# A change to a kernel

A Trainium2 kernel in Tile. Each change is traced through the code before it is run; then its result is given, and at the end why.

## The kernel

This version passes the check below. Parts that the changes do not touch are left out, as marked.

~~~python
from contextlib import ExitStack
from itertools import chain, islice
import concourse.bass as bass
import concourse.tile as tile
from concourse import mybir
from concourse.masks import make_identity
from concourse._compat import with_exitstack
F32 = mybir.dt.float32
BF16 = mybir.dt.bfloat16
F16 = mybir.dt.float16
F32R = mybir.dt.float32r
U8 = mybir.dt.uint8
I32 = mybir.dt.int32
AF = mybir.ActivationFunctionType
ALU = mybir.AluOpType
AX = mybir.AxisListType
PSUM = bass.MemoryType.PSUM
DRAM = bass.MemoryType.DRAM
P = 128
N = 6250
D = 512
DC = D // P
NT = -(-N // P)
NP = NT * P
NTAIL = N - (NT - 1) * P
# ... lines 26 to 28 left out
H = 8
F = 1408
FC = F // P
NX = 16
CAP = int(1.2 * N / NX)
SLOTS = 512
EPS = 1e-5
GROUP = 8
SB = SLOTS // P
GE = 16
NG = NT + 1
NE = NG * GE
TW = 2 * H
TSCALE = 2.0 ** 8
XSCALE = 2.0 ** 11
X0SCALE = 2.0 ** 8
WSCALE = 2.0 ** 14
HSCALE = 2.0 ** -3
BIG = 1.5 * 2.0 ** 23
NL = 13
QC = 4
NQ = P * QC * NL
HALF = (4, 5, 6, 7, 12, 13, 14, 15)
PRODUCT = (HALF + (0, 1),)
# ... lines 53 to 63 stand in the diff
    return NTAIL if t == NT - 1 else P
def edges(t):
    return ETAIL if t == ET - 1 else P
def group(i):
    return (i + 8) // GE
def tiles_of(g):
    return list(range(max(0, GE * g - 8), min(GE * g + 8, ET)))
def base(i):
    return min(max(8 * i - 64, 0), N + P - 1 - (N - 1) % P - P)
def offset(i):
    return base(i) - P * (group(i) - 1)
@with_exitstack
def fast_kernel(
    ctx: ExitStack,
    tc: tile.TileContext,
    src_i, dst_i, src_r,
# ... lines 80 to 82 left out
    alpha, gw_t, gb,
    sw_t, sb, ew_t, eb,
    out,
):
    nc = tc.nc
    vec, act, pe, pool, sp = nc.vector, nc.scalar, nc.tensor, nc.gpsimd, nc.sync
    const = ctx.enter_context(tc.tile_pool(name="const", bufs=1))
    dram = ctx.enter_context(tc.tile_pool(name="dram", bufs=1, space=DRAM))
# ... lines 91 to 95 left out
    xs_d = dram.tile([NP, D], F32, name="xs_d")
    hi_d = dram.tile([2, ET - 1, P], F16, name="hi_d")
    moe_d = dram.tile([NP, 2 * D], F32, name="moe_d")
    ident = const.tile([P, P], F32, name="ident")
    make_identity(nc, ident)
    ident_h = const.tile([P, P], F16, name="ident_h")
    vec.tensor_copy(ident_h, ident)
    iota_f = const.tile([P, 2 * P], F32, name="iota_f")
    pool.iota(iota_f, pattern=[[1, 2 * P]], base=0, channel_multiplier=0,
              allow_small_or_imprecise_dtypes=True)
    zeros = const.tile([P, D], F16, name="zeros")
    vec.memset(zeros, 0.0)
    dw = const.tile([P, NE], F16, name="dw")
    vec.memset(dw, -1.0)
    iota_w = const.tile([P, P, 4], F16, name="iota_w")
    vec.tensor_copy(iota_w, iota_f[:, :P].rearrange("p (w o) -> p w o", o=1).to_broadcast([P, P, 4]))
    dinv = const.tile([P, NT], F32, name="dinv")
    cinv = const.tile([P, NT], F32, name="cinv")
    sf = const.tile([P, NT], F32, name="sf")
    vec.memset(sf[:, NT - 1:], 0.0)
    act.dma_start(sf[:, :NT - 1], sf_m)
    act.dma_start(sf[:NTAIL, NT - 1:], sf_t)
    def zero_psum(ap):
        pe.matmul(ap, zeros[:, :ap.shape[0]], zeros[:, :ap.free_size()], start=True, stop=True)
    def rsqrt(pl, o, v):
# ... lines 121 to 133 stand in the diff
        k = len(srcs)
        ag = pl.tile([P, k, 2], F32, name=f"ln_ag{k}")
        for j, s in enumerate(srcs):
            st = pl.tile([P, 6], F32, name="ln_st", bufs=4)
            vec.bn_stats(st, s)
            vec.bn_aggr(ag[:, j, :], st)
        mv = pl.tile([P, 3, k], F32, name=f"ln_mv{k}")
        vec.tensor_scalar(mv[:, 0, :], ag[:, :, 1], EPS, None, op0=ALU.add)
        rsqrt(pl, mv[:, 1, :], mv[:, 0, :])
        vec.scalar_tensor_tensor(mv[:, 2, :], ag[:, :, 0], -1.0, mv[:, 1, :], op0=ALU.mult, op1=ALU.mult)
        return mv
    def ln_apply(o, s, mv, j):
        act.activation(o, s, AF.Identity, scale=mv[:, 1, j:j + 1], bias=mv[:, 2, j:j + 1])
    def transpose4(ps, s, name="tp", bufs=1):
        tp = ps.tile([P, DC, P], F32, name=name, bufs=bufs)
        for c in range(DC):
            pe.transpose(tp[:, c, :], s[:, c * P:(c + 1) * P], ident)
        return tp
    def col(v, shape):
        return v.rearrange("p (t o) -> p t o", o=1).to_broadcast(shape)
    def split3(pl, o, v, shape, name):
        for s in range(3):
            vec.tensor_copy(o[:, :, s, :], v)
            if s < 2:
                vec.tensor_tensor(v, v, o[:, :, s, :], op=ALU.subtract)
    def split2(o, v, scale):
        vec.tensor_scalar(o[:, :, 0, :], v, scale, None, op0=ALU.mult)
        vec.scalar_tensor_tensor(o[:, :, 1, :], v, scale, o[:, :, 0, :], op0=ALU.mult, op1=ALU.subtract)
    def one_hots(pl, g, bufs):
        o = pl.tile([P, 4, P, 4], F16, name="oh", bufs=bufs)
        vec.tensor_tensor(o, iota_w.rearrange("p (o w) k -> p o w k", o=1).to_broadcast([P, 4, P, 4]),
                          dw[:, g * GE:(g + 1) * GE].rearrange("p (a o k) -> p a o k", o=1, k=4).to_broadcast([P, 4, P, 4]),
                          op=ALU.is_equal)
        return o
    pidx = const.tile([P, QC], F32, name="pidx")
# ... lines 169 to 175 stand in the diff
                     table.rearrange("(c p l) w -> p c (l w)", p=P, l=NL))
        def ask_products(g):
            batches = []
            for i in tiles_of(g):
                if which(i):
                    if batches and batches[-1][-1] == i - 1 and len(batches[-1]) < nb:
                        batches[-1].append(i)
                    else:
                        batches.append([i])
            res = []
            for bt in batches:
                k, i0 = len(bt), bt[0]
                w = k * P
                hr = scratch(0)[:, :nb * P].bitcast(F16).rearrange("p (c e) -> p c e", c=2)
                sp.dma_start(hr[:, :, :w], hi_d[:, i0:i0 + k, :].rearrange("(o c) k e -> o c (k e)", o=1).to_broadcast([P, 2, w]))
                oq = wk.tile([P, QC, nb * P], F16, name="oq")
                vec.tensor_scalar(oq[:, :2, :w], hr[:, :, :w], pidx[:, 0:1], None, op0=ALU.is_equal)
                na = ON_ACT[k > 2]
                for c in range(2, na):
                    vec.tensor_scalar(oq[:, c, :w], hr[:, 0, :w], pidx[:, c:c + 1], None, op0=ALU.is_equal)
                if na < QC:
                    d = scratch(1)[:, :nb * P].bitcast(F16).rearrange("p (c e) -> p c e", c=2)
                    for c in range(na, QC):
                        act.activation(d[:, c - na, :w], hr[:, 0, :w], AF.Abs, bias=npidx[:, c:c + 1])
                    act.activation(oq[:, na:, :w], d[:, :QC - na, :w], AF.Relu, scale=-1.0, bias=1.0)
                pg = bank().rearrange("p (k w) -> p k w", w=P)
                for q in range(k):
                    for c in range(QC):
                        for s in range(2):
                            pe.matmul(pg[:, q, :NL * H].rearrange("p (l h) -> p l h", l=NL),
                                      oq[:, c, q * P:(q + 1) * P], tab[:, c, :, s, :],
                                      start=(c == 0 and s == 0), stop=(c == QC - 1 and s == 1))
                res.append((bt, pg))
            return res
        def take_products(res, msgs):
            n = sum(len(bt) for bt, _ in res)
            if not n:
                return
            m32 = wk.tile([P, most, H], F32, name="m32")[:, :n, :]
            q = 0
            for bt, pg in res:
                k, c = len(bt), bt[0] + 8
                for l in (8, 4, 2, 1):
                    w = min(l, NL - l) * H
                    o = pg[:, :k, :w]
                    if l == 1:
                        o = m32[:, q:q + k, :]
                        act.copy(o, pg[:, :k, :w])
                    vec.copy_predicated(o, col(lo_bit[:, l.bit_length() - 1, c:c + k], [P, k, w]), pg[:, :k, l * H:l * H + w])
                q += k
            m2 = wk.tile([P, most, 2, H], F16, name="m2", bufs=3)[:, :n]
# ... lines 227 to 233 left out
    def gather_group(pl, g, table, which=lambda i: True):
        msg = pl.tile([P, GE, TW], F16, name="msg", bufs=6)
        res = {}
        for j, i in enumerate(tiles_of(g)):
# ... lines 238 to 240 left out
            pool.indirect_dma_start(
                out=msg[:n, j, :], out_offset=None, in_=table[:, :],
                in_offset=bass.IndirectOffsetOnAxis(ap=src_i[:n, i + 8:i + 9], axis=0))
            res[i] = msg[:, j, :]
        return res
    def open_group(ps, g, own):
        acc = ps.tile([TW, 2 * P], F32, name="acc", bufs=2)
# ... lines 248 to 250 left out
                      skip_group_check=True)
        return acc
    def scatter(i, msg, oh, acc):
        n, j, off = edges(i), (i + 8) % GE, offset(i)
        pe.matmul(acc[:, off:off + P], msg[:n], oh[:n, j // 4, :, j % 4], start=False, stop=True,
                  skip_group_check=True)
    wpool = ctx.enter_context(ExitStack())
    wp = wpool.enter_context(tc.tile_pool(name="wp", bufs=1))
    wq = [wp.tile([P, c, n], F16, name=f"w{m}h") for m, (c, n) in enumerate(((DC, F), (DC, F), (FC, D)))]
    wdl = wp.tile([P, FC, D], F16, name="w2l")
    wm = wp.tile([P, 3], F32, name="wm")
    rwm = wp.tile([P, 3], F32, name="rwm")
    sT = wp.tile([P, 2, DC, FC], F32, name="sT")
    gnn = ctx.enter_context(ExitStack())
# ... lines 265 to 271 stand in the diff
        if m not in loaded_w:
            k, n = ((FC, D), (FC, D), (DC, F))[m]
            ws = ws_all[:, :k * n].rearrange("p (k n) -> p k n", n=n)
            sp.dma_start(ws, (wg_n, wu_n, wd_n)[m].rearrange("(k p) n -> p k n", p=P))
            loaded_w[m] = ws
        return loaded_w[m]
    loaded_w = {}
    w1_s = gp.tile([P, DC, H], F32, name="w1_s")
    sp.dma_start(w1_s, w1.rearrange("(c p) h -> p c h", p=P))
    for i, r in enumerate((b1, gamma, beta)):
        act.dma_start(rowc[:, i, :], r.to_broadcast([P, H]))
    XB = [list(range(b, min(b + 4, NT))) for b in range(0, NT, 4)]
    def load_x(pl, blk, name, eng, bufs=None):
        xt = pl.tile([P, 4, D], F32, name=name, bufs=bufs)
# ... lines 286 to 294 left out
    with tc.tile_pool(name="a_ps", bufs=2, space=PSUM) as ps, \
            tc.tile_pool(name="a_x", bufs=4) as xp, \
            tc.tile_pool(name="a_wk", bufs=3) as wk:
        xts = {b: load_x(xp, XB[b], "xt", sp) for b in range(4)}
        sp.dma_start(t2[NP:, :].rearrange("(p r) w -> p (r w)", p=P), zeros[:, :TW * (NQ - NP) // P])
        sp.dma_start(t1[NP:, :].rearrange("(p r) w -> p (r w)", p=P), zeros[:, :TW * (NQ - NP) // P])
        d16 = wk.tile([P, 2, NE], F16, name="d16", bufs=1)
        iota_c = wk.tile([P, 16, 2 * GE], F16, name="iota_c", bufs=1)
        vec.tensor_copy(iota_c, col(iota_f[:, :16], [P, 16, 2 * GE]))
        w13 = wk.tile([P, DC, 3 * H + 1], BF16, name="w13", bufs=1)
        split3(wk, w13[:, :, :3 * H].rearrange("p c (s h) -> p c s h", s=3), w1_s, None, "w1")
        vec.memset(w13[:, :, 3 * H:], 1.0)
        ones_b = wk.tile([P, P], BF16, name="ones_b", bufs=1)
        vec.memset(ones_b, 1.0)
        csum = wk.tile([P, 1, H], F32, name="csum", bufs=1)
# ... lines 310 to 314 left out
        def pattern(name, per):
            t = wk.tile([P, NG, GE], I32, name=name, bufs=1)
            pool.iota(t, pattern=[[per, NG], [0, GE]], base=-per, channel_multiplier=0)
            return t.rearrange("p g j -> p (g j)")[:, A:B]
        ti = wk.tile([P, NE], I32, name="ti", bufs=1)
        tj = wk.tile([P, NE], I32, name="tj", bufs=1)
        bs = wk.tile([P, NE], I32, name="bs", bufs=1)
        pool.iota(bs, pattern=[[8, NE]], base=-P, channel_multiplier=0)
        vec.tensor_scalar(bs, bs, 0, base(ET - 1), op0=ALU.max, op1=ALU.min)
        vec.tensor_tensor(dw[:, A:B], dst_i[:, A:B], bs[:, A:B], op=ALU.subtract)
        vec.tensor_scalar(ti[:, A:B], dst_i[:, A:B], 15, None, op0=ALU.bitwise_and)
        vec.tensor_copy(d16[:, 0, A:B], ti[:, A:B])
        vec.tensor_scalar(tj[:, A:B], dst_i[:, A:B], 4, None, op0=ALU.logical_shift_right)
        vec.tensor_tensor(d16[:, 1, A:B], tj[:, A:B], pattern("pat_8", 8), op=ALU.subtract)
        pc = ps.tile([16, 8 * (NG + 2)], F32, name="pc", bufs=1)
        zero_psum(pc)
        def count(g):
# ... lines 332 to 335 left out
            getattr(nc, eng).tensor_tensor(o[:, :, :, :k], iota_c.rearrange("p w (m k) -> p w m k", m=2)[:, :, :, :k],
                              d16[:, :, a:a + k].rearrange("p (o m) k -> p o m k", o=1).to_broadcast([P, 16, 2, k]),
                              op=ALU.is_equal)
            for j, i in enumerate(ts):
# ... lines 340 to 343 left out
        def degrees():
            dg = wk.tile([16, NP // 16], F32, name="dg", bufs=1)
            vec.tensor_copy(dg, pc[:, 8:8 + NP // 16])
            pd = ps.tile([P, DC, P], F32, name="tp", bufs=3)
# ... lines 348 to 355 left out
            degs.append(dr)
        def roots():
# ... lines 358 to 362 left out
            vec.reciprocal(vr[:, 3, :], vr[:, 2, :])
            pd2 = ps.tile([P, DC, P], F32, name="tp", bufs=3)
# ... lines 365 to 367 left out
            vec.tensor_copy(cinv, pd2[:, 1, :NT])
# ... lines 369 to 371 left out
            vec.tensor_tensor(rd[:, 1, :], vr[:, 2, :], rd[:, 0, :], op=ALU.subtract)
            pool.dma_start(rd_d.rearrange("s (t p) -> t s p", p=P), rd.bitcast(F32))
        def send(a, e):
            k = e - a
            sh = [P, k, H]
# ... lines 377 to 379 left out
            m = wk.tile([P, NT, H], F32, name="m0")[:, :k, :]
            vec.tensor_tensor(m, col(nm[:, a:e], sh), csum.to_broadcast(sh), op=ALU.mult)
# ... lines 382 to 385 left out
            sp.dma_start(t1[a * P:e * P, :].rearrange("(k p) w -> p k w", p=P),
                          hp.rearrange("p k s h -> p k (s h)"))
        spl = getattr(nc, SPLIT_ENGINE)
        def quotient(o, v):
            spl.tensor_scalar(o, v, -float(NL // 2), 1.0 / NL, op0=ALU.add, op1=ALU.mult)
            spl.tensor_scalar(o, o, BIG, None, op0=ALU.add)
            spl.tensor_scalar(o, o, -BIG, None, op0=ALU.add)
        def split_src():
            sr = wk.tile([71, 11 * P], I32, name="sr", bufs=1)
# ... lines 395 to 402 left out
            spl.tensor_scalar(hh2, hh_, -float(P), None, op0=ALU.add)
            pool.dma_start(hi_d[1].rearrange("(q r) e -> q (r e)", q=71), hh2)
            hf = wk.tile([P, NE], F32, name="hf", bufs=1)
            lo_f = wk.tile([P, NE], F32, name="lo_f", bufs=1)
            spl.tensor_copy(lo_f[:, A:B], src_i[:, A:B])
            quotient(hf[:, A:B], lo_f[:, A:B])
            spl.scalar_tensor_tensor(lo_f[:, A:B], hf[:, A:B], -float(NL), lo_f[:, A:B], op0=ALU.mult, op1=ALU.add)
            lo_i = wk.tile([P, NE], U8, name="lo_i", bufs=1)
# ... lines 411 to 414 left out
        for b, blk in enumerate(XB):
# ... lines 416 to 436 left out
            for j, t in enumerate(blk):
                tp = transpose4(ps, xt[:, j, :], bufs=3)
# ... lines 439 to 456 left out
    with tc.tile_pool(name="c_ps", bufs=2, space=PSUM) as ps, \
            tc.tile_pool(name="c_w", bufs=1) as cw, \
            tc.tile_pool(name="c_wk", bufs=3) as wk:
        ones = cw.tile([P, P], F32, name="ones")
# ... lines 461 to 469 left out
        def ternary(o, w, scale):
            k = w.free_size() // P
            ab = wk.tile([P, 4, P], F32, name="q_ab", bufs=2)[:, :k, :]
# ... lines 473 to 490 left out
        def quantize():
# ... lines 492 to 501 left out
            sc = cw.tile([P, DC, FC], F32, name="q_sc")
# ... lines 503 to 557 left out
        for g in range(NG):
            ahead = ask_products(g + 1) if g + 1 < NG else []
            oh = one_hots(wk, g, 3)
# ... lines 561 to 566 left out
            st = wk.tile([TW, 2 * P], F32, name="st", bufs=3)
# ... lines 568 to 589 left out
    fw = ffn.enter_context(tc.tile_pool(name="f_w", bufs=1))
# ... lines 591 to 601 left out
    carry = [None]
    with tc.tile_pool(name="f_ps", bufs=1, space=PSUM) as ps, \
            tc.tile_pool(name="f_x", bufs=3) as xp, \
            tc.tile_pool(name="f_wk", bufs=2) as wk, tc.manual_schedule(engines=MANUAL):
        ask_products, take_products = products(
            wk, lambda: ps.tile([P, 512], F32, name="big", bufs=6), t2, lambda i: i in early, 2,
            max(len(js) for js in EARLY), dst_i.bitcast(F16)[:, :QC * NL * TW], lambda q: wk.tile([P, D], F32, name=("xs", "z")[q]))
        ready = {}
        def conv_steps(wk, ps, blk, first, aT):
# ... lines 611 to 613 left out
            for g in range(first, blk[-1] + 2):
# ... lines 615 to 621 left out
                def end(g=g, box=box):
# ... lines 623 to 630 left out
                    if g < NG - 1:
                        carry[0] = fw.tile([TW, P], F32, name="carry", bufs=2)
                        act.copy(carry[0], acc[:, P:])
                yield lambda g=g: ask_early(g)
                yield lambda g=g: ask_early(g + 1)
                yield start
                for i in tiles_of(g):
                    yield lambda i=i, box=box: scatter(i, msgs.pop(i), box["oh"], box["acc"])
                yield end
        wz = wk.tile([P, D], F32, name="xn")[:KZ]
# ... lines 641 to 663 left out
        def prepare_x(xt, j, t, aT, sx):
# ... lines 665 to 668 left out
            vec.scalar_tensor_tensor(xt[:, j, :], z, sf[:, t:t + 1], xt[:, j, :], op0=ALU.mult, op1=ALU.add,
                                     accum_out=sx[:, j:j + 1])
        def norms(xt, js, sx):
# ... lines 672 to 675 left out
            for q, j in enumerate(js):
                sq = wk.tile([P, D], F32, name="xn")
                act.activation(sq, xt[:, j, :], AF.Square, bias=nm[:, 0, q:q + 1], accum_out=nm[:, 1, q:q + 1])
# ... lines 679 to 682 left out
        def two_parts(xt, mv, j, q):
            xn = wk.tile([P, D], F32, name="xn")
            ln_apply(xn, xt[:, j, :], mv, q)
            row = wk.tile([P, 2, D], F16, name="row")
            act.activation(row[:, 0, :], xn, AF.Copy, scale=XSCALE)
            vec.scalar_tensor_tensor(row[:, 1, :], xn, XSCALE, row[:, 0, :], op0=ALU.mult, op1=ALU.subtract)
            return row.rearrange("p s d -> p (s d)")
        def preparation(bi, first):
            blk = BL[bi]
            aT = aTs[bi % 2]
            n0, n1 = blk[0] * P, (blk[-1] + 1) * P
            for r, q in ((0, 0), (32, 0), (64, 1)):
                act.dma_start(aT[r + TW:r + TW + 1, :len(blk), :].rearrange("p k n -> p (k n)").bitcast(F32), rd_d[q:q + 1, n0:n1])
            xt = load_x(xp, blk, "fx", sp, bufs=3)
# ... lines 697 to 702 left out
            def turn(j):
                sp.dma_start_transpose(xT[:, :, j, :], two_parts(xt, box["mv"], j, j))
            one = [lambda j=j, t=t: prepare_x(xt, j, t, aT, sx) for j, t in enumerate(blk)] + [norm]
            two = [lambda j=j: turn(j) for j in range(k)]
            steps = list(conv_steps(wk, ps, blk, first, aT))
            return box, steps, one, two
        dh, dl = wq[2], wdl
        def unit(f, k, box, hh, hl):
            w = k * P
            fs = slice(f * P, (f + 1) * P)
            p = [ps.tile([P, 4 * P], F32, name="big", bufs=6)[:, :w] for _ in range(2)]
            for c in range(DC):
                for m in range(2):
                    for s, b in enumerate((box["xh"], box["xl"])):
                        pe.matmul(p[m].rearrange("p (k n) -> p k n", k=k), wq[m][:, c, fs], b[:, c, :k, :],
                                  start=(c == 0 and s == 0), stop=True, skip_group_check=True)
                    if c < DC - 1:
                        with tc.high_priority():
                            if m in BY_ACT[c]:
                                act.activation(p[m], p[m], AF.Copy, scale=sr[:, m, c, f:f + 1])
                            else:
                                vec.tensor_scalar(p[m], p[m], sr[:, m, c, f:f + 1], None, op0=ALU.mult)
                    elif m == 0:
                        sg = wk.tile([P, 4 * P], F32, name="sg")[:, :w]
                        act.activation(sg, p[0], AF.Silu, scale=fc[:, 0, f:f + 1])
                    else:
                        h32 = wk.tile([P, 4 * P], F32, name="h32")[:, :w]
                        vec.scalar_tensor_tensor(h32, p[1], fc[:, 1, f:f + 1], sg, op0=ALU.mult, op1=ALU.mult)
                        act.copy(hh[:, f, :w], h32)
                        vec.tensor_tensor(hl[:, f, :w], h32, hh[:, f, :w], op=ALU.subtract)
                    yield
        def finish(blk, xt, js, sx):
# ... lines 735 to 737 left out
            for q, j in enumerate(js):
                t = blk[j]
                sp.dma_start(tab_d[t * P:(t + 1) * P, :], two_parts(xt, mvo, j, q))
                xs = wk.tile([P, D], F32, name="xs")
                act.activation(xs, xt[:, j, :], AF.Identity, scale=rs1[:, q:q + 1], bias=mvo[:, 2, q:q + 1])
                sp.dma_start(xs_d[t * P:(t + 1) * P, :], xs)
        def downward(blk, xt, hh, hl):
            k = len(blk)
            for j in range(k):
                po = ps.tile([P, D], F32, name="big", bufs=6)
                for f in range(FC):
                    for s, (a, b) in enumerate(((hh, dh), (hh, dl), (hl, dh))):
                        pe.matmul(po, a[:, f, j * P:(j + 1) * P], b[:, f, :], start=(f == 0 and s == 0),
                                  stop=(f == FC - 1 and s == 2))
                    if f < FC - 1:
                        yield
# ... lines 754 to 756 left out
                vec.scalar_tensor_tensor(xt[:, j, :], po, fd, xt[:, j, :], op0=ALU.mult, op1=ALU.add,
                                         accum_out=so[:, j % 2:j % 2 + 1])
                if j == js[-1]:
                    finish(blk, xt, js, so)
                yield
        box, steps, one, two = preparation(0, 0)
# ... lines 763 to 765 left out
        with tc.high_priority():
            for step in one + two:
                step()
        down, old = iter(()), iter(())
        for bi, blk in enumerate(BL):
            k = len(blk)
            more = bi + 1 < len(BL)
            if more:
                box2, steps, one, two = preparation(bi + 1, blk[-1] + 2)
                ask(blk[-1] + 9)
            else:
                steps, one, two = [], [], []
# ... lines 778 to 792 left out
            for f in range(FC):
# ... lines 794 to 801 left out
                if f >= f1:
                    for s in one[(f - f1) * 2:(f - f1 + 1) * 2]:
                        s()
                if f >= f2:
                    for s in two[(f - f2) * 2:(f - f2 + 1) * 2]:
                        s()
            for _ in down:
                pass
            for s in chain(work, one[(FC - f1) * 2:], two[(FC - f2) * 2:]):
                s()
            last = (blk, box["x"], hh, hl)
            if more:
                box = box2
        for _ in old:
            pass
        for _ in downward(*last):
            pass
# ... lines 819 to 883 stand in the diff
                for s in range(2):
                    for c in range(DC):
                        pe.matmul(ag[:, c, off:off + P], xg[:n, s * D + c * P:s * D + (c + 1) * P],
# ... lines 887 to 929 stand in the diff
            lg = wk.tile([P, NX], F32, name="lg")
            vec.tensor_reduce(lg, pr[:, :3, :].rearrange("p s e -> p e s"), AX.X, ALU.add)
            vec.scalar_tensor_tensor(lg, lg, 1.0 / XSCALE, sb_s, op0=ALU.mult, op1=ALU.add)
            m = wk.tile([P, 16], F32, name="m")
            mx, best, nmx, tot, prob, pos, nk, lo, blk_, pa0, jj = (m[:, q:q + 1] for q in range(11))
            vec.tensor_reduce(mx, lg, AX.X, ALU.max)
            o0 = wk.tile([P, NX], F32, name="o0")
            vec.scalar_tensor_tensor(o0, lg, mx, rev, op0=ALU.is_equal, op1=ALU.mult)
# ... lines 938 to 952 stand in the diff
            else:
# ... lines 954 to 1037 stand in the diff
    vec, sp = nc.vector, nc.sync
    top = ctx.enter_context(tc.tile_pool(name="top", bufs=1))
    src_i = top.tile([P, NE], I32, name="src_i")
    dst_i = top.tile([P, NE], I32, name="dst_i")
    vec.memset(src_i[:, ET + 7:ET + 8], 0)
    vec.memset(dst_i[:, ET + 7:ET + 8], base(ET - 1))
    nc.scalar.dma_start(dst_i[:, 8:ET + 7], dst_m)
    nc.scalar.dma_start(dst_i[:ETAIL, ET + 7:ET + 8], dst_t)
    nc.scalar.dma_start(src_i[:, 8:ET + 7], src_m)
    nc.scalar.dma_start(src_i[:ETAIL, ET + 7:ET + 8], src_t)
    fast_kernel(tc, src_i, dst_i, src_r, x, sf_m, sf_t, *rest[:6], wg_n, wu_n, wd_n, *rest[9:])
def kernel(**inputs):
    import numpy as np
    import concourse.bacc as bacc
# ... lines 1052 to 1056 left out
    src_m, src_t = columns(i["src"], ET)
    dst_m, dst_t = columns(i["dst"], ET)
    sf_m, sf_t = columns(i["node_vec1"].reshape(-1), NT)
    given = {
        "x": i["x"], "src_m": src_m, "src_t": src_t, "dst_m": dst_m, "dst_t": dst_t,
        "sf_m": sf_m, "sf_t": sf_t, "src_r": i["src"][:(ET - 1) * P],
# ... lines 1063 to 1067 left out
        "alpha": i["L1_gnn_alpha"].reshape(1, 1), "gw_t": i["L1_gnn_W"].T,
        "gb": i["L1_gnn_b"].reshape(1, -1),
        "sw_t": i["L1_ffn_switch_w"].T, "sb": i["L1_ffn_switch_b"].reshape(1, -1),
        "ew_t": i["L1_ffn_expert_w"].transpose(0, 2, 1), "eb": i["L1_ffn_expert_b"],
# ... lines 1072 to 1074 left out
    for name, a in given.items():
        a = np.ascontiguousarray(a)
        arrays[f"in_{name}_dram"] = a
        args.append(nc.dram_tensor(f"in_{name}_dram", a.shape, mybir.dt.from_np(a.dtype),
                                   kind="ExternalInput").ap())
    args.append(nc.dram_tensor("out_0_dram", (N, D), F32, kind="ExternalOutput").ap())
# ... lines 1081 to 1084 left out
~~~

## The check

Each version is built for the chip and then run in the instruction-level simulator with its race detector on. The run must end, and the outputs must be finite and agree with the reference within bounds. A version can fail by a data race, a semaphore race, a deadlock, NaN or inf, wrong values, a read of memory that it has not written, or a refusal by the build. The simulator fills memory that was never written with NaN and refuses most reads of bytes that still belong to an earlier tile. Tile gives a tile its slot at its first write; tiles of one tag take their slots in the order in which the code first writes them, while other ready work may be reordered; a deadlock over slots is found when the kernel is built. The race detector takes semaphore waits and drains, with what follows from them, as order. Queue order serves between TensorE's matmuls and transposes, except in the row-tile case below; on another engine it does not order a compute instruction's write after an earlier compute instruction's read, whatever the distance. It also counts as data races, when nothing orders them, two engines on one PSUM bank and 32-partition quadrant, reads included; two matmuls from different row tiles of one tiling mode into one bank and quadrant; and two Pool instructions in which different Q7 cores both read or both write the same 16 partitions, the cores being counted from each operand's start partition. A wait on an engine's compute instruction covers its earlier compute instructions. Most reads of SBUF or PSUM bytes last written under another tensor's name are refused, padding included.

## Change 1, to the kernel above

~~~diff
--- before.py
+++ after.py
@@ -53,11 +53,19 @@
 EARLY = [HALF] * 6
 ON_ACT = (2, 3)
 NBATCH = 4
+ESCALE = 2.0 ** 10
+WEVERY = 3
+XG = 9
+MO = 2
+XN = 1
+OB = 2
+CW = 1
+BLOCKS = 42
 QUANT_FROM = 0
 COUNT_ENGINES = ('vector',)
 SPLIT_ENGINE = 'vector'
 MANUAL = {mybir.EngineType.PE}
-SIZES = [2,4]+[4]*10+[3]
+SIZES = [3, 3] + [4] * 10 + [3]
 BY_ACT = ((0,), (0,), (0,))
 PLAN = ((0, (0, 3, 3, 5)),)
 def rows(t):
@@ -121,13 +129,13 @@
         n, k = v.shape
         i = pl.tile([P, k], I32, name=f"rs_i{k}")[:n]
         vec.tensor_scalar(i, v.bitcast(I32), 1, None, op0=ALU.logical_shift_right)
-        y0 = pl.tile([P, k], F32, name=f"rs_y{k}")[:n]
+        y0 = pl.tile([P, k], F32, name=f"rs_y{k}", bufs=2)[:n]
         vec.tensor_scalar(y0.bitcast(I32), i, -1, 0x5F3759DF, op0=ALU.mult, op1=ALU.add)
         for it in range(3):
             a = pl.tile([P, k], F32, name=f"rs_a{k}")[:n]
             vec.scalar_tensor_tensor(a, y0, -0.5, y0, op0=ALU.mult, op1=ALU.mult)
             vec.tensor_tensor(a, a, v, op=ALU.mult)
-            y1 = o if it == 2 else pl.tile([P, k], F32, name=f"rs_y{k}")[:n]
+            y1 = o if it == 2 else pl.tile([P, k], F32, name=f"rs_y{k}", bufs=2)[:n]
             vec.scalar_tensor_tensor(y1, a, 1.5, y0, op0=ALU.add, op1=ALU.mult)
             y0 = y1
     def ln_stats(pl, srcs):
@@ -169,7 +177,6 @@
     pool.iota(pidx, pattern=[[P, QC]], base=0, channel_multiplier=1, allow_small_or_imprecise_dtypes=True)
     npidx = const.tile([P, QC], F32, name="npidx")
     vec.tensor_scalar(npidx, pidx, -1.0, None, op0=ALU.mult)
-    lo_bit = const.tile([P, 4, NE], U8, name="lo_bit")
     def products(wk, bank, table, which, nb, most, tab, scratch):
         tab = tab.rearrange("p (c l s h) -> p c l s h", c=QC, l=NL, s=2)
         sp.dma_start(tab.rearrange("p c l s h -> p c (l s h)"),
@@ -265,7 +272,8 @@
     gp = gnn.enter_context(tc.tile_pool(name="gp", bufs=1))
     hs1 = gp.tile([P, NT, H], F32, name="hs1")
     hp1 = gp.tile([P, NT, 2, H], F16, name="hp1")
-    hp2 = const.tile([P, NT, 2, H], F16, name="hp2")
+    hp2 = wp.tile([P, NT, 2, H], F16, name="hp2")
+    lo_bit = wp.tile([P, 4, NE], U8, name="lo_bit")
     rowc = gp.tile([P, 3, H], F32, name="rowc")
     ws_all = gp.tile([P, FC * D], F32, name="ws_all")
     def load_weights(m):
@@ -819,65 +827,106 @@
     ffn.close()
     wpool.close()
     inv = ctx.enter_context(tc.tile_pool(name="inv", bufs=1))
-    ig = inv.tile([P, NX * SB], I32, name="ig")
-    isc = inv.tile([P, NX * SB], I32, name="isc")
-    loaded = {}
-    def weights(e):
-        if e not in loaded:
-            we = inv.tile([P, DC, D], F32, name="we", bufs=2)
-            act.dma_start(we, ew_t[e].rearrange("(c p) f -> p c f", p=P))
-            be = inv.tile([P, D], F32, name="be", bufs=3)
-            act.dma_start(be, eb[e:e + 1, :].to_broadcast([P, D]))
-            weh = inv.tile([P, DC, D], F32R, name="weh", bufs=3)
-            wel = inv.tile([P, DC, D], F32R, name="wel", bufs=3)
-            act.copy(weh, we)
-            vec.tensor_tensor(wel, we, weh, op=ALU.subtract)
-            loaded[e] = (weh, wel, be)
-        return loaded[e]
-    ip = inv.tile([P, NX * SB], F32, name="ip")
+    V = NX * SB
+    ig = inv.tile([P, V], I32, name="ig")
+    isc = inv.tile([P, V], I32, name="isc")
+    ips = inv.tile([P, V], F32, name="ips")
+    ev = inv.tile([1, V], I32, name="ev")
+    used = inv.tile([1, 1], I32, name="used")
+    wx = inv.tile([P, NX, 2, DC, D], F16, name="wx")
+    eb3 = inv.tile([3 * NX, D], BF16, name="eb3")
+    eb_of = inv.tile([3 * NX, V], BF16, name="eb_of")
     with tc.tile_pool(name="e_ps", bufs=1, space=PSUM) as ps, \
             tc.tile_pool(name="e_w", bufs=1) as ew, \
-            tc.tile_pool(name="e_wk", bufs=2) as wk:
-        pidx = ew.tile([P, 1], F32, name="pidx")
-        pool.iota(pidx, pattern=[[1, 1]], base=0, channel_multiplier=1, allow_small_or_imprecise_dtypes=True)
-        tok1 = ew.tile([P, NT], F32, name="tok1")
-        pool.iota(tok1, pattern=[[P, NT]], base=1, channel_multiplier=1, allow_small_or_imprecise_dtypes=True)
-        rev = ew.tile([P, NX], F32, name="rev")
-        pool.iota(rev, pattern=[[-1, NX]], base=NX, channel_multiplier=0, allow_small_or_imprecise_dtypes=True)
+            tc.tile_pool(name="e_wk", bufs=1) as wk:
+        def half(src):
+            for c in range(0, DC, CW):
+                st = wk.tile([P, CW, D], F32, name="st")
+                act.dma_start(st, src.rearrange("(c p) f -> p c f", p=P)[:, c:c + CW, :])
+                yield slice(c, c + CW), st
+        def take_parts(o, src):
+            for c, st in half(src):
+                act.activation(o[:, 0, c, :], st, AF.Copy, scale=ESCALE)
+                vec.scalar_tensor_tensor(o[:, 1, c, :], st, ESCALE, o[:, 0, c, :], op0=ALU.mult, op1=ALU.subtract)
+        def whole(name, shape, pattern, base=0, per=0):
+            t = ew.tile(shape, F32, name=name)
+            pool.iota(t, pattern=pattern, base=base, channel_multiplier=per, allow_small_or_imprecise_dtypes=True)
+            return t
+        pidx = whole("pidx", [P, 1], [[1, 1]], per=1)
+        tok1 = whole("tok1", [P, NT], [[P, NT]], base=1, per=1)
+        rev = whole("rev", [P, NX], [[-1, NX]], base=NX)
+        back = whole("back", [P, V], [[1, V]], base=-V)
+        bound = whole("bound", [P, SB], [[P, SB]])
+        ones = ew.tile([P, P], F32, name="ones")
+        vec.memset(ones, 1.0)
         earlier = ew.tile([P, P], F16, name="earlier")
         vec.tensor_scalar(earlier, iota_f[:, :P], pidx, None, op0=ALU.is_gt)
         ones_h = ew.tile([P, P], F16, name="ones_h")
         vec.memset(ones_h, 1.0)
+        pi = ew.tile([P, 2], I32, name="pi")
+        pool.iota(pi, pattern=[[0, 2]], base=0, channel_multiplier=1)
+        vec.tensor_scalar(pi[:, 0:1], pi[:, 0:1], SB.bit_length() - 1, NX - 1, op0=ALU.logical_shift_right, op1=ALU.bitwise_and)
+        vec.tensor_scalar(pi[:, 1:2], pi[:, 1:2], SB - 1, None, op0=ALU.bitwise_and)
+        ej = ew.tile([P, 2], F32, name="ej")
+        vec.tensor_copy(ej, pi)
+        e_p, j_p = ej[:, 0:1], ej[:, 1:2]
+        e_oh = ew.tile([P, NX], F32, name="e_oh")
+        vec.tensor_scalar(e_oh, iota_f[:, :NX], e_p, None, op0=ALU.is_equal)
+        ei = ew.tile([P, P], I32, name="ei")
+        pool.iota(ei, pattern=[[1, P]], base=0, channel_multiplier=0)
+        vec.tensor_scalar(ei, ei, SB.bit_length() - 1, NX - 1, op0=ALU.logical_shift_right, op1=ALU.bitwise_and)
+        below = ew.tile([P, P], F32, name="below")
+        vec.tensor_copy(below, ei)
+        first = ew.tile([P, 2], F32, name="first")
+        vec.tensor_scalar(first[:, 0:1], pidx, float(V), None, op0=ALU.is_lt)
+        vec.tensor_scalar(first[:, 1:2], j_p, 0.0, None, op0=ALU.is_equal)
+        vec.tensor_tensor(first[:, 0:1], first[:, 0:1], first[:, 1:2], op=ALU.mult)
+        vec.tensor_scalar(below, below, e_p, first[:, 0:1], op0=ALU.is_gt, op1=ALU.mult)
+        e_col = ew.tile([P, 3 * NX], F32, name="e_col")
+        vec.tensor_scalar(e_col, ones[:, :3 * NX], e_p, None, op0=ALU.mult)
+        j2_p = ew.tile([P, 1], F32, name="j2_p")
+        vec.tensor_scalar(j2_p, pidx, float(V), float(V), op0=ALU.is_ge, op1=ALU.mult)
+        vec.tensor_tensor(j2_p, j2_p, j_p, op=ALU.add)
+        qi = ew.tile([3 * NX, 1], I32, name="qi")
+        pool.iota(qi, pattern=[[0, 1]], base=0, channel_multiplier=1)
+        vec.tensor_scalar(qi, qi, NX - 1, None, op0=ALU.bitwise_and)
+        q_p = ew.tile([3 * NX, 1], F32, name="q_p")
+        vec.tensor_copy(q_p, qi)
+        b32 = wk.tile([NX, D], F32, name="xn3", bufs=XN)
+        act.dma_start(b32, eb)
+        vec.tensor_scalar(b32, b32, XSCALE * ESCALE, None, op0=ALU.mult)
+        bp = wk.tile([NX, 3, D], BF16, name="mo", bufs=MO)
+        for q in range(3):
+            vec.tensor_copy(bp[:, q, :], b32)
+            if q < 2:
+                vec.tensor_tensor(b32, b32, bp[:, q, :], op=ALU.subtract)
+            sp.dma_start(eb3[q * NX:(q + 1) * NX, :], bp[:, q, :])
         al = ew.tile([P, 1], F32, name="al")
         act.dma_start(al, alpha.to_broadcast([P, 1]))
-        ab = ew.tile([P, D], F32, name="ab")
+        ab = dst_i.bitcast(F32)[:, :D]
         act.dma_start(ab, gb.to_broadcast([P, D]))
         vec.tensor_scalar(ab, ab, al, None, op0=ALU.mult)
         sc = ew.tile([P, NT], F32, name="sc")
-        vec.tensor_scalar(sc, cinv, al, 1.0 / XSCALE, op0=ALU.mult, op1=ALU.mult)
-        gw_s = ew.tile([P, DC, D], F32, name="gw_s")
-        act.dma_start(gw_s, gw_t.rearrange("(c p) f -> p c f", p=P))
-        gwh = ew.tile([P, DC, D], F32R, name="gwh")
-        gwl = ew.tile([P, DC, D], F32R, name="gwl")
-        act.copy(gwh, gw_s)
-        vec.tensor_tensor(gwl, gw_s, gwh, op=ALU.subtract)
+        vec.tensor_scalar(sc, cinv, al, 1.0 / ESCALE, op0=ALU.mult, op1=ALU.mult)
+        gw2 = ew.tile([P, 2, DC, D], F16, name="gw2")
+        take_parts(gw2, gw_t)
         sw_s = ew.tile([P, DC, NX], F32, name="sw_s")
         act.dma_start(sw_s, sw_t.rearrange("(c p) f -> p c f", p=P))
         sw3 = ew.tile([P, DC, 3, NX], BF16, name="sw3")
         split3(wk, sw3, sw_s, None, "sw")
         sb_s = ew.tile([P, NX], F32, name="sb_s")
         act.dma_start(sb_s, sb.to_broadcast([P, NX]))
-        pinv = ps.tile([P, NX * SB, 2], F32, name="pinv", bufs=1)
+        pinv = ps.tile([P, P], F32, name="pinv")
         run = None
         carry = None
         for g in range(NG):
             ag = ps.tile([P, DC, 2 * P], F32, name="ag", bufs=2)
             for b in range(2):
                 zero_psum(ag[:, 2 * b:2 * b + 2, :].rearrange("p a b -> p (a b)"))
-            oh = one_hots(wk, g, 2)
+            oh = one_hots(wk, g, OB)
             for i in tiles_of(g):
                 n, off, j = edges(i), offset(i), (i + 8) % GE
-                xg = wk.tile([P, 2 * D], F16, name="xg", bufs=8)
+                xg = wk.tile([P, 2 * D], F16, name="xg", bufs=XG)
                 pool.indirect_dma_start(
                     out=xg[:n, :], out_offset=None, in_=tab_d[:, :],
                     in_offset=bass.IndirectOffsetOnAxis(ap=src_i[:n, i + 8:i + 9], axis=0))
@@ -887,43 +936,41 @@
                                   oh[:n, j // 4, :, j % 4],
                                   start=False, stop=True, skip_group_check=True)
             if g == 0:
-                carry = wk.tile([P, DC, P], F32, name="carry")
+                carry = wk.tile([P, DC, P], F32, name="carry", bufs=2)
                 act.copy(carry, ag[:, :, P:])
                 continue
             t = g - 1
-            if t in (NT // 2, NT // 2 + 8):
-                weights(int(t != NT // 2))
+            if t % WEVERY == 0 and t // WEVERY < NX:
+                take_parts(wx[:, t // WEVERY], ew_t[t // WEVERY])
             aT = wk.tile([P, DC, P], F32, name="aT")
             vec.tensor_tensor(aT, ag[:, :, :P], carry, op=ALU.add)
             if g < NG - 1:
-                carry = wk.tile([P, DC, P], F32, name="carry")
+                carry = wk.tile([P, DC, P], F32, name="carry", bufs=2)
                 act.copy(carry, ag[:, :, P:])
-            ah = wk.tile([P, DC, P], F32R, name="ah")
-            act.copy(ah, aT)
-            alo = wk.tile([P, DC, P], F32R, name="alo")
-            vec.tensor_tensor(alo, aT, ah, op=ALU.subtract)
-            pw = ps.tile([P, D], F32, name="pw", bufs=1)
+            a2 = wk.tile([P, 2, DC, P], F16, name="a2")
+            act.activation(a2[:, 0], aT, AF.Copy, scale=1.0 / XSCALE)
+            vec.scalar_tensor_tensor(a2[:, 1], aT, 1.0 / XSCALE, a2[:, 0], op0=ALU.mult, op1=ALU.subtract)
+            pw = ps.tile([P, D], F32, name="pw")
             for c in range(DC):
-                for s, (a, b) in enumerate(((ah, gwh), (ah, gwl), (alo, gwh))):
-                    pe.matmul(pw, a[:, c, :], b[:, c, :], start=(c == 0 and s == 0), stop=(c == DC - 1 and s == 2))
-            xs = wk.tile([P, D], F32, name="xs")
-            sp.dma_start(xs, xs_d[t * P:(t + 1) * P, :])
-            vec.tensor_tensor(xs, xs, ab, op=ALU.add)
-            mo = wk.tile([P, 2 * D], F32, name="mo")
+                for a, b in ((0, 0), (0, 1), (1, 0)):
+                    pe.matmul(pw, a2[:, a, c, :], gw2[:, b, c, :], start=(c == 0 and a + b == 0), stop=(c == DC - 1 and a == 1))
+            mo = wk.tile([P, 2 * D], F32, name="mo", bufs=MO)
             xhl, x3 = mo[:, :D].bitcast(F16), mo[:, D:]
-            xn = wk.tile([P, D], F32, name="xn3")
-            vec.scalar_tensor_tensor(x3, pw, sc[:, t:t + 1], xs, op0=ALU.mult, op1=ALU.add)
+            sp.dma_start(x3, xs_d[t * P:(t + 1) * P, :])
+            vec.tensor_tensor(x3, x3, ab, op=ALU.add)
+            xn = wk.tile([P, D], F32, name="xn3", bufs=XN)
+            vec.scalar_tensor_tensor(x3, pw, sc[:, t:t + 1], x3, op0=ALU.mult, op1=ALU.add)
             mv = ln_stats(wk, [x3])
             ln_apply(xn, x3, mv, 0)
             act.activation(xhl[:, :D], xn, AF.Copy, scale=XSCALE)
             vec.scalar_tensor_tensor(xhl[:, D:], xn, XSCALE, xhl[:, :D], op0=ALU.mult, op1=ALU.subtract)
             sp.dma_start(moe_d[t * P:(t + 1) * P, :], mo)
-            tp = ps.tile([P, 2 * DC, P], F16, name="tph", bufs=1)
+            tp = ps.tile([P, 2 * DC, P], F16, name="tph")
             for c in range(2 * DC):
                 pe.transpose(tp[:, c, :], xhl[:, c * P:(c + 1) * P], ident_h)
             xT = wk.tile([P, 2 * DC, P], F16, name="xT")
             act.copy(xT, tp)
-            pr = ps.tile([P, 5, NX], F32, name="pr", bufs=1)
+            pr = ps.tile([P, 5, NX], F32, name="pr")
             for c in range(2 * DC):
                 pe.matmul(pr[:, :3, :].rearrange("p s e -> p (s e)"), xT[:, c, :],
                           sw3[:, c % DC].rearrange("p s e -> p (s e)"), start=(c == 0), stop=(c == 2 * DC - 1))
@@ -938,15 +985,13 @@
             vec.tensor_reduce(best, o0, AX.X, ALU.max)
             oh = wk.tile([P, NX], F16, name="ohx")
             vec.tensor_scalar(oh, rev, best, None, op0=ALU.is_equal)
+            pe.matmul(pr[:, 3, :], earlier, oh, start=True, stop=True)
+            pe.matmul(pr[:, 4, :], ones_h, oh, start=True, stop=True)
             vec.tensor_scalar(nmx, mx, -1.0, None, op0=ALU.mult)
             ex = wk.tile([P, NX], F32, name="ex")
-            act.activation(ex, lg, AF.Exp, bias=nmx)
-            vec.tensor_reduce(tot, ex, AX.X, ALU.add)
-            vec.reciprocal(prob, tot)
-            pe.matmul(pr[:, 3, :], earlier, oh, start=True, stop=True)
-            pe.matmul(pr[:, 4, :], ones_h, oh, start=True, stop=True)
+            act.activation(ex, lg, AF.Exp, bias=nmx, accum_out=tot)
             cnt = wk.tile([P, NX], F32, name="cnt")
-            run2 = wk.tile([P, NX], F32, name="run")
+            run2 = wk.tile([P, NX], F32, name="run", bufs=2)
             if run is None:
                 vec.tensor_copy(cnt, pr[:, 3, :])
                 vec.tensor_copy(run2, pr[:, 4, :])
@@ -954,84 +999,103 @@
                 vec.tensor_tensor(cnt, pr[:, 3, :], run, op=ALU.add)
                 vec.tensor_tensor(run2, pr[:, 4, :], run, op=ALU.add)
             run = run2
-            vec.tensor_tensor(cnt, cnt, oh, op=ALU.mult)
-            vec.tensor_reduce(pos, cnt, AX.X, ALU.add)
+            junk = wk.tile([P, NX], F32, name="junk")
+            vec.scalar_tensor_tensor(junk, cnt, 1.0, oh, op0=ALU.mult, op1=ALU.mult, accum_out=pos)
+            vec.reciprocal(prob, tot)
+            vec.scalar_tensor_tensor(junk[:, :SB - 1], bound[:, 1:], pos, ones[:, :SB - 1], op0=ALU.is_le, op1=ALU.mult,
+                                     accum_out=jj)
+            vec.scalar_tensor_tensor(lo, jj, -float(P), pos, op0=ALU.mult, op1=ALU.add)
             vec.tensor_scalar(nk, pos, float(CAP), None, op0=ALU.is_ge)
-            vec.tensor_tensor(pa0, prob, nk, op=ALU.mult)
-            n = rows(t)
-            ob = wk.tile([P, D], F32, name="ob")
-            vec.scalar_tensor_tensor(ob, xn, pa0, x3, op0=ALU.mult, op1=ALU.add)
-            sp.dma_start(out[t * P:t * P + n, :], ob[:n])
-            mi = wk.tile([P, 3], I32, name="mi")
-            vec.tensor_copy(mi[:, 0:1], pos)
-            vec.tensor_scalar(mi[:, 1:2], mi[:, 0:1], P - 1, None, op0=ALU.bitwise_and)
-            vec.tensor_scalar(mi[:, 2:3], mi[:, 0:1], 7, None, op0=ALU.logical_shift_right)
-            vec.tensor_copy(lo, mi[:, 1:2])
-            vec.tensor_copy(jj, mi[:, 2:3])
-            vec.tensor_scalar(blk_, best, -float(SB), float(NX * SB), op0=ALU.mult, op1=ALU.add)
-            vec.tensor_tensor(blk_, blk_, jj, op=ALU.add)
+            vec.scalar_tensor_tensor(blk_, best, -float(SB), jj, op0=ALU.mult, op1=ALU.add)
             vec.scalar_tensor_tensor(blk_, nk, 4096.0, blk_, op0=ALU.mult, op1=ALU.add)
             ol = wk.tile([P, P], F32, name="ol")
             vec.tensor_scalar(ol, iota_f[:, :P], lo, None, op0=ALU.is_equal)
-            mv2 = wk.tile([P, NX * SB, 2], F32, name="mv2")
-            vec.tensor_scalar(mv2[:, :, 0], iota_f[:, :NX * SB], blk_, tok1[:, t:t + 1], op0=ALU.is_equal, op1=ALU.mult)
-            vec.tensor_scalar(mv2[:, :, 1], iota_f[:, :NX * SB], blk_, prob, op0=ALU.is_equal, op1=ALU.mult)
-            pe.matmul(pinv.rearrange("p a b -> p (a b)"), ol, mv2.rearrange("p a b -> p (a b)"),
-                      start=(t == 0), stop=(t == NT - 1))
-        it = wk.tile([P, NX * SB], F32, name="it")
-        vec.tensor_scalar(it, pinv[:, :, 0], -1.0, 0.0, op0=ALU.add, op1=ALU.max)
+            mv2 = wk.tile([P, 2, V], F32, name="mv2")
+            vec.tensor_scalar(mv2[:, 0, :], back, blk_, tok1[:, t:t + 1], op0=ALU.is_equal, op1=ALU.mult)
+            vec.tensor_scalar(mv2[:, 1, :], back, blk_, prob, op0=ALU.is_equal, op1=ALU.mult)
+            pe.matmul(pinv, mv2.rearrange("p a b -> p (a b)"), ol, start=(t == 0), stop=(t == NT - 1))
+            vec.tensor_tensor(pa0, prob, nk, op=ALU.mult)
+            n = rows(t)
+            vec.scalar_tensor_tensor(xn, xn, pa0, x3, op0=ALU.mult, op1=ALU.add)
+            sp.dma_start(out[t * P:t * P + n, :], xn[:n])
+        z = wk.tile([P, 8], F32, name="z")
+        count, nb, over, place = (z[:, q:q + 1] for q in range(4))
+        j4 = wk.tile([P, NX], F32, name="junk")
+        vec.scalar_tensor_tensor(j4, run, 1.0, e_oh, op0=ALU.mult, op1=ALU.mult, accum_out=count)
+        vec.scalar_tensor_tensor(j4[:, :SB], bound, count, ones[:, :SB], op0=ALU.is_lt, op1=ALU.mult, accum_out=nb)
+        pl = ps.tile([P, 5, NX], F32, name="pr")
+        pe.matmul(pl[:, 0, 0:1], below, nb, start=True, stop=True)
+        vec.tensor_scalar(over, j_p, nb, 4096.0, op0=ALU.is_ge, op1=ALU.mult)
+        vec.tensor_tensor(over, over, j2_p, op=ALU.add)
+        vec.tensor_tensor(place, pl[:, 0, 0:1], over, op=ALU.add)
+        perm = wk.tile([P, 2 * V], F32, name="perm")
+        vec.tensor_scalar(perm, iota_f[:, :2 * V], place, None, op0=ALU.is_equal)
+        pT = wk.tile([P, P], F32, name="pT")
+        vec.tensor_copy(pT, pinv)
+        px = ps.tile([P, 4, P], F32, name="pw")
+        pe.matmul(px[:, 0, :], pT, perm, start=True, stop=True)
+        pe.matmul(px[:3 * NX, 1, :V], e_col, perm[:, :V], start=True, stop=True)
+        pe.matmul(px[:1, 2, :1], nb, first[:, 0:1], start=True, stop=True)
+        it = wk.tile([P, V], F32, name="it")
+        vec.tensor_scalar(it, px[:, 0, :V], -1.0, 0.0, op0=ALU.add, op1=ALU.max)
         vec.tensor_copy(ig, it)
-        vec.tensor_scalar(it, pinv[:, :, 0], 0.0, 65536.0, op0=ALU.is_equal, op1=ALU.mult)
-        it2 = wk.tile([P, NX * SB], F32, name="it2")
-        vec.scalar_tensor_tensor(it2, pinv[:, :, 0], -1.0, it, op0=ALU.add, op1=ALU.add)
+        vec.tensor_copy(ev, px[:1, 1, :V])
+        vec.tensor_scalar(eb_of, px[:3 * NX, 1, :V], q_p, None, op0=ALU.is_equal)
+        it2 = wk.tile([P, V], F32, name="it2")
+        vec.tensor_scalar(it2, px[:, 0, :V], 0.0, 65536.0, op0=ALU.is_equal, op1=ALU.mult)
+        vec.scalar_tensor_tensor(it2, px[:, 0, :V], -1.0, it2, op0=ALU.add, op1=ALU.add)
         vec.tensor_copy(isc, it2)
-        vec.tensor_copy(ip, pinv[:, :, 1])
-    with tc.tile_pool(name="i_ps", bufs=2, space=PSUM) as ps, \
-            tc.tile_pool(name="i_wk", bufs=2) as wk:
-        sent = []
+        vec.tensor_scalar(ips, px[:, 0, V:], 1.0 / (XSCALE * ESCALE), None, op0=ALU.mult)
+        vec.tensor_copy(used, px[:1, 2, :1])
+    sent = []
+    def experts(ps, wk, a, e):
         rws, cols = {}, {}
         def ask_rows(s):
-            if s < NX * SB:
+            if s < e:
                 rws[s] = wk.tile([P, 2 * D], F32, name="r", bufs=8)
                 pool.indirect_dma_start(
                     out=rws[s], out_offset=None, in_=moe_d[:, :],
                     in_offset=bass.IndirectOffsetOnAxis(ap=ig[:, s:s + 1], axis=0))
         def turn(s):
-            if s < NX * SB:
+            if s < e:
                 xhl = rws[s][:, :D].bitcast(F16)
                 tp = ps.tile([P, 2, DC, P], F16, name="tph", bufs=2)
                 for q in range(2):
                     for c in range(DC):
                         pe.transpose(tp[:, q, c, :], xhl[:, q * D + c * P:q * D + (c + 1) * P], ident_h)
-                b = wk.tile([P, 2, DC, P], F32R, name="b", bufs=3)
-                act.copy(b, tp)
-                cols[s] = b
-        for s in range(6):
+                cols[s] = wk.tile([P, 2, DC, P], F16, name="b", bufs=3)
+                act.copy(cols[s], tp)
+        for s in range(a, a + 6):
             ask_rows(s)
-        turn(0)
-        for e in range(NX):
-            weh, wel, be = weights(e)
-            if e + 1 < NX:
-                weights(e + 1)
-            for j in range(SB):
-                s = e * SB + j
-                turn(s + 1)
-                r, b = rws.pop(s), cols.pop(s)
-                py = ps.tile([P, D], F32, name="py", bufs=4)
-                for c in range(DC):
-                    for q, (u, v) in enumerate(((0, weh), (0, wel), (1, weh))):
-                        pe.matmul(py, b[:, u, c, :], v[:, c, :], start=(c == 0 and q == 0), stop=(c == DC - 1 and q == 2))
-                y = wk.tile([P, D], F32, name="y", bufs=3)
-                vec.scalar_tensor_tensor(y, py, 1.0 / XSCALE, be, op0=ALU.mult, op1=ALU.add)
-                o = wk.tile([P, D], F32, name="o", bufs=4)
-                vec.scalar_tensor_tensor(o, y, ip[:, s:s + 1], r[:, D:], op0=ALU.mult, op1=ALU.add)
-                ask_rows(s + 6)
-                st = pool.indirect_dma_start(
-                    out=out[:, :], out_offset=bass.IndirectOffsetOnAxis(ap=isc[:, s:s + 1], axis=0),
-                    in_=o, in_offset=None, bounds_check=N - 1, oob_is_err=False)
-                for p in sent:
-                    tc.declare_no_dep(st.ins, p.ins, reason="each token has one slot at most")
-                sent.append(st)
+        turn(a)
+        for s in range(a, e):
+            turn(s + 1)
+            r, b = rws.pop(s), cols.pop(s)
+            x = nc.values_load(ev[:, s:s + 1], engines=(mybir.EngineType.PE,), min_val=0, max_val=NX - 1,
+                               skip_runtime_bounds_check_because="a sum of at most one expert's number")
+            py = ps.tile([P, D], F32, name="py", bufs=4)
+            pe.matmul(py, eb_of[:, s:s + 1].to_broadcast([3 * NX, P]), eb3, start=True, stop=False)
+            for c in range(DC):
+                for u, v in ((0, 0), (0, 1), (1, 0)):
+                    pe.matmul(py, b[:, u, c, :], wx[:, bass.ds(x, 1), v, c, :].rearrange("p o f -> p (o f)"),
+                              start=False, stop=(c == DC - 1 and u == 1))
+            o = wk.tile([P, D], F32, name="o", bufs=4)
+            vec.scalar_tensor_tensor(o, py, ips[:, s:s + 1], r[:, D:], op0=ALU.mult, op1=ALU.add)
+            ask_rows(s + 6)
+            st = pool.indirect_dma_start(
+                out=out[:, :], out_offset=bass.IndirectOffsetOnAxis(ap=isc[:, s:s + 1], axis=0),
+                in_=o, in_offset=None, bounds_check=N - 1, oob_is_err=False)
+            for p in sent:
+                tc.declare_no_dep(st.ins, p.ins, reason="each token has one slot at most")
+            sent.append(st)
+    with tc.tile_pool(name="i_ps", bufs=2, space=PSUM) as ps, \
+            tc.tile_pool(name="i_wk", bufs=2) as wk:
+        experts(ps, wk, 0, BLOCKS)
+    more = nc.values_load(used[0:1, 0:1])
+    with tc.If(more > BLOCKS):
+        with tc.tile_pool(name="j_ps", bufs=2, space=PSUM) as ps, \
+                tc.tile_pool(name="j_wk", bufs=2) as wk:
+            experts(ps, wk, BLOCKS, V)
 @with_exitstack
 def whole_kernel(ctx, tc, x, src_m, src_t, dst_m, dst_t, sf_m, sf_t, src_r, wg_n, wu_n, wd_n, *rest):
     nc = tc.nc
~~~

### Trace

1. Hunks in order.
- Constants are added and `SIZES` becomes `[3,3]+[4]*10+[3]`.
- `rs_y{k}` gets `bufs=2`.
- `lo_bit` and `hp2` move from `const` to `wp`.
- `inv` gains `wx`, `eb3`, `eb_of`, `ev`, `used` and `ips`. `e_wk` drops to `bufs=1`. Index tables are added, `ab` aliases `dst_i`, and `gw2` is F16.
- Tile loop: expert weights load into `wx`, `a2` is F16, and `x3` is loaded into `mo`.
- Routing uses `accum_out` sums, `pinv` is transposed, and `xn` is updated in place.
- Tail: blocks are compacted through `pl` (tag `pr`) and `px` (tag `pw`). `experts` indexes `wx` by register and is split at 42 by `tc.If`.

2. Small hunks. `SIZES` sums to 3+3+40+3 = 49 = NT. The lines that use it with `EARLY` and `ask` are left out. In `rsqrt`, `y0` takes slot 0 and trip 0's `y1` takes slot 1. Trip 1's `y1` needs slot 0, whose last reader is trip 0's final instruction, and trip 2 writes `o`. Two slots suffice. `lo_bit` and `hp2` are read by no printed line after `wpool.close()`.

3. SBUF per partition in stage e, with tiles rounded up to 32 B.
- `top`: 2×3200 = 6400.
- `const`: 512+256+1024+1024+1600+1024+3×224+64 = 6176.
- `inv`: `wx` 16·2·4·512·2 = 131072, plus 4×256+32+1024+128, gives 133280.
- `e_w`: `gw2` 8192 plus 4064 of small tiles gives 12256.
- `e_wk`: `st` 2048, `xn3` 2048, `mo` 8192, `oh` 8192, `xg` 9×2048 = 18432, `carry` 4096, and `aT`, `a2`, `xT` 6144 together give 49152. Small tiles add 3456, so 52608.

The total is 210720 B. The Trainium skill, "SBUF — State Buffer", gives about 208 KiB usable. That leaves about 2,100 B. Lines 91 to 95 are left out, and the printed tiles fit. `i_wk` needs 32768+6144+8192 = 47104, less than `e_w` plus `e_wk`.

4. PSUM. `ag` takes 2 banks × 2, and `pw`, `tph`, `pr`, `pinv` take one each, 8 in all. `px` is [P,4,128] F32 = 2048 B and reuses tag `pw`. `pl` reuses `pr`. The expert stage takes 2+4 = 6 banks.

5. Can a single slot deadlock? `b32` (tag `xn3`) is last read by the q=2 copy into `bp`, before the first `xn`. `bp` (tag `mo`) is freed by three DMAs into `eb3`. The tags read while their successor is written are `run` and `rs_y`, both `bufs=2`; `carry` also has 2. `st` is loaded, read twice and released. `junk`, `m` and `a2` end within their trip. No cycle appears.

6. `ab = dst_i.bitcast(F32)[:, :D]` is 2048 B of a 3200 B row. The DMA writes all of it under the tile's own name before the multiply by `al` reads it. The stage-e gathers read `src_i`, and `one_hots` reads `dw`, so the old contents of `dst_i` are dead.

7. `wx` coverage. `t % 3 == 0 and t // 3 < 16` holds at t = 0, 3, …, 45, giving experts 0 to 15, all within t ≤ 48. `half` yields c = 0..3 and both parts are written. The register index is at most 15, so every read hits written bytes.

8. Scales. `aT` carries XSCALE, `a2` removes it, `gw2` carries ESCALE, and `sc` divides by ESCALE. `start=(c == 0 and a + b == 0)` marks only the first matmul. In `experts`, x·2^11 times w·2^10 plus bias·2^21 is multiplied by `ips` = prob/2^21, giving prob·(xW+b). The low part of `a2` may go subnormal in F16, an absolute error near 3e-8, which is negligible.

9. Routing. The accumulator is taken as a sum along the free axis; for the VectorE form with `op1=ALU.mult` the Trainium skill does not say. `pos` = Σ cnt·oh. `jj` counts 128, 256, 384 ≤ pos, so pos 300 gives jj 2 and lo 44. `best` = 16−e, so `blk_` = 4e+jj−64, matching `back` = −64..−1. For pos ≥ 468 the added 4096 matches nothing. `pinv[(a,v), lo]` holds tokens on partitions 0–63 and probabilities on 64–127. The moved `start=True` matmuls into `pr[:, 3]` and `pr[:, 4]` depend on `oh`, hence follow the finished `pr[:, :3]` group and its read. `pinv` has its own bank, so its open group keeps its bits.

10. Compaction. `e_p` = (p>>2)&15 and `j_p` = p&3. `nb` counts 0, 128, 256, 384 < count, at most 4. `below[k,m]` is 1 where k < 64, j = 0 and e(m) > e(k), so `pl[m]` is the number of blocks before expert e(m). With nb = 2 for expert 0 and 3 for expert 1:
- p=0,1 go to places 0,1, and p=2,3 to places above 4096.
- p=4,5,6 go to places 2,3,4.
- p=68 goes to 64+2.

Places of p < 64 stay below 64. `px[:, 0, :V]` is the tokens, `px[:, 0, V:]` the probabilities, `px[:48, 1, :V]` the expert, and `px[0, 2, 0]` is Σ nb. An unused slot has token 0, so `ig` = 0, `isc` = 65535 (skipped by `bounds_check`) and expert 0. The three `start=True` matmuls share a bank, but the Trainium skill, "PSUM — Partial Sum Buffer", says such a start clears bits, not data, and none accumulates. Every read of `px` lies inside a written region, with one PSUM input per instruction, all on VectorE.

11. Bias matmul. `eb_of[q, s]` = (e_s == q&15) selects three BF16 parts, on partitions e, 16+e and 32+e. The 48-row operands start at partition 0, as do the following 128-row matmuls, so no two row tiles meet in `py`. It carries the only `start=True`, and it writes the whole bank.

12. `experts` by hand. For (0,42), rows 0–5 are asked and `turn(0)` runs. Trip s turns s+1 and asks s+6, so at most 7 of 8 `r` slots are live. At s=41 `turn(42)` and `ask_rows(47)` are skipped by `s < e`. For (42,64) the same runs only when `used` > 42; otherwise those slots are empty. The scatters name distinct rows, and only the scatter pairs are declared independent, so the edges from the earlier plain stores to `out` remain.

13. Builder-dependent forms: a step-0 stationary operand, a register-indexed moving operand, a PE `values_load` register for each block, pools opened inside `tc.If`, and `declare_no_dep` across the `If`. On these the Trainium skill does not say, and no printed line shows a refusal.

14. Weighing. No certain fault was found. The possible ones, in the order met, are a build refusal (the margin of about 2,100 B, or a form in step 13), then an effect of `SIZES` in the left-out lines. The riskiest new access is `wx[:, bass.ds(x, 1), v, c, :]`. It is closed by `take_parts(wx[:, t // WEVERY], …)` writing all 16 experts, and by `ev` lying in 0..15. The forecast is a pass.

Verdict before the run: it passes the check (chance of passing: 66 in 100).

### Result

The version passed the check.

## Why change 1 passed

A near version deadlocked:

~~~text
DeadlockException: Deadlock detected!
Tile xs_24756 (needed by I-24757, InstDMACopy from kernel.py::955) is waiting for a slot of tag 'xs' (without tag= or offset=, a tile's tag is its name) of pool 'e_wk' (bufs=1); all of that tag's slots are held by xs_24448.
Tile rs_y1_24467 (needed by I-24468, InstTensorScalarPtr from kernel.py::135) is waiting for a slot of tag 'rs_y1' (without tag= or offset=, a tile's tag is its name) of pool 'e_wk' (bufs=1); all of that tag's slots are held by rs_y1_24462.
[cut]
~~~

From that version to this one (the hunks that bear on the fault; 8 others are left out):

~~~diff
--- before.py
+++ after.py
@@ -126,5 +130,5 @@
         i = pl.tile([P, k], I32, name=f"rs_i{k}")[:n]
         vec.tensor_scalar(i, v.bitcast(I32), 1, None, op0=ALU.logical_shift_right)
-        y0 = pl.tile([P, k], F32, name=f"rs_y{k}")[:n]
+        y0 = pl.tile([P, k], F32, name=f"rs_y{k}", bufs=2)[:n]
         vec.tensor_scalar(y0.bitcast(I32), i, -1, 0x5F3759DF, op0=ALU.mult, op1=ALU.add)
         for it in range(3):
@@ -132,5 +136,5 @@
             vec.scalar_tensor_tensor(a, y0, -0.5, y0, op0=ALU.mult, op1=ALU.mult)
             vec.tensor_tensor(a, a, v, op=ALU.mult)
-            y1 = o if it == 2 else pl.tile([P, k], F32, name=f"rs_y{k}")[:n]
+            y1 = o if it == 2 else pl.tile([P, k], F32, name=f"rs_y{k}", bufs=2)[:n]
             vec.scalar_tensor_tensor(y1, a, 1.5, y0, op0=ALU.add, op1=ALU.mult)
             y0 = y1
@@ -944,19 +948,17 @@
                 carry = wk.tile([P, DC, P], F32, name="carry", bufs=2)
                 act.copy(carry, ag[:, :, P:])
-            ah = wk.tile([P, DC, P], F32R, name="ah")
-            act.copy(ah, aT)
-            alo = aT.bitcast(F32R)
-            vec.tensor_tensor(alo, aT, ah, op=ALU.subtract)
+            a2 = wk.tile([P, 2, DC, P], F16, name="a2")
+            act.activation(a2[:, 0], aT, AF.Copy, scale=1.0 / XSCALE)
+            vec.scalar_tensor_tensor(a2[:, 1], aT, 1.0 / XSCALE, a2[:, 0], op0=ALU.mult, op1=ALU.subtract)
             pw = ps.tile([P, D], F32, name="pw")
             for c in range(DC):
-                for s, (a, b) in enumerate(((ah, gwh), (ah, gwl), (alo, gwh))):
-                    pe.matmul(pw, a[:, c, :], b[:, c, :], start=(c == 0 and s == 0), stop=(c == DC - 1 and s == 2))
-            xs = wk.tile([P, D], F32, name="xs")
-            sp.dma_start(xs, xs_d[t * P:(t + 1) * P, :])
-            vec.tensor_tensor(xs, xs, ab, op=ALU.add)
-            mo = wk.tile([P, 2 * D], F32, name="mo", bufs=2)
+                for a, b in ((0, 0), (0, 1), (1, 0)):
+                    pe.matmul(pw, a2[:, a, c, :], gw2[:, b, c, :], start=(c == 0 and a + b == 0), stop=(c == DC - 1 and a == 1))
+            mo = wk.tile([P, 2 * D], F32, name="mo", bufs=MO)
             xhl, x3 = mo[:, :D].bitcast(F16), mo[:, D:]
-            xn = wk.tile([P, D], F32, name="xn3")
-            vec.scalar_tensor_tensor(x3, pw, sc[:, t:t + 1], xs, op0=ALU.mult, op1=ALU.add)
+            sp.dma_start(x3, xs_d[t * P:(t + 1) * P, :])
+            vec.tensor_tensor(x3, x3, ab, op=ALU.add)
+            xn = wk.tile([P, D], F32, name="xn3", bufs=XN)
+            vec.scalar_tensor_tensor(x3, pw, sc[:, t:t + 1], x3, op0=ALU.mult, op1=ALU.add)
             mv = ln_stats(wk, [x3])
             ln_apply(xn, x3, mv, 0)
@@ -1015,6 +1017,6 @@
             vec.tensor_tensor(pa0, prob, nk, op=ALU.mult)
             n = rows(t)
-            vec.scalar_tensor_tensor(xs, xn, pa0, x3, op0=ALU.mult, op1=ALU.add)
-            sp.dma_start(out[t * P:t * P + n, :], xs[:n])
+            vec.scalar_tensor_tensor(xn, xn, pa0, x3, op0=ALU.mult, op1=ALU.add)
+            sp.dma_start(out[t * P:t * P + n, :], xn[:n])
         z = wk.tile([P, 8], F32, name="z")
         count, nb, over, place = (z[:, q:q + 1] for q in range(4))
~~~

The weakest place was the drop of `e_wk` from `bufs=2` to `bufs=1`. Every tag there without its own count now has one slot, including those of the helper `rsqrt`, which `ln_stats(wk, [x3])` calls with k = 1 (tag `rs_y1`).

The rule comes from the code and the message: an instruction that reads one tile of a tag and first writes the next needs two slots. `vec.scalar_tensor_tensor(y1, a, 1.5, y0, op0=ALU.add, op1=ALU.mult)` reads `y0` and first writes `y1`, both named `rs_y{k}`. With one slot, `y1` waits for the release of `y0`, and that release waits for this instruction.

The near version lacks `bufs=2` on both `rs_y{k}` lines. Its message says `rs_y1_24467` waits for a slot of tag `rs_y1` in `e_wk` (bufs=1), held by `rs_y1_24462`. The `xs` entry likely follows from it: `xs_24448` is held by `vec.scalar_tensor_tensor(xs, xn, pa0, x3, ...)` and the store to `out`, which need `xn` and so the stalled `rsqrt`. The rest of the message is cut.

The original kernel was protected by the `bufs=2` of `e_wk`. This version puts `bufs=2` on both lines, so three tiles alternate over two slots and the last trip writes `o`; `run` has `bufs=2` for the same reason. A slot deadlock found while building gives no program, so nothing reaches a chip.

The trace in hindsight. Steps 2 and 5 decided it: they ran the `rs_y` slots by hand and tied the two-slot need to `run` and `rs_y`. In step 10, "Places of p < 64 stay below 64" holds only for blocks in use, since the others go to 4096 and above, as the same step shows for p=2,3. The byte total recounts to 210720 and both PSUM counts hold.

The pass settles, for the build and the simulator, the forms listed in step 13, the space margin of step 3, the summing `accum_out` assumed in step 9, and the effect of `SIZES`; on the chip these are not run. The result does not show whether `used` exceeded 42, so the body of `tc.If` is settled for the build only. Steps 2 and 3 rested on left-out lines, steps 9 and 13 on unknown builder behaviour. Step 14 named the `wx` index as the riskiest access; the near version failed on the single-slot tag instead.

To carry over. When a pool's default `bufs` drops to 1, go through every tag allocated from it, including those in helpers that receive the pool, and look for an instruction that reads one tile of a tag while first writing the next. As long as such an instruction stays, its tag needs at least two slots, for example by its own `bufs=2`.
